# A change to a kernel

A Trainium2 kernel in raw Bass. Each change is traced through the code before it is run; then its result is given, and at the end why.

## The kernel

This version passes the check below. Parts that the changes do not touch are left out, as marked.

~~~python
from contextlib import ExitStack
import concourse.bass as bass
from concourse import mybir
ALU = mybir.AluOpType
ACT = mybir.ActivationFunctionType
AX = mybir.AxisListType
F32 = mybir.dt.float32
BF16 = mybir.dt.bfloat16
I32 = mybir.dt.int32
U32 = mybir.dt.uint32
P = 128
EPS = 1e-5
CONV_B, BG_F, BG_I, FORGET, CONV_W, LN_G, LN_B, COND, CENT, SMALL = 0, 3, 6, 9, 12, 24, 32, 40, 42, 50
def ge(eng, sem, value):
    if isinstance(value, int) and value <= 0:
        return
    eng.wait_ge(sem, value)
def ge_apart(eng, sem, value, passed):
    ge(eng, sem, value)
    if not isinstance(value, int):
        eng.sem_inc(passed, 1)
def adaln_block_kernel(nc, x_d, WiT_d, WgT_d, WoT_d, small_d, w1_d, b1_d, w2_d, b2_d, wmod_d, out_d):
    B, T, D = x_d.shape
    HID = WgT_d.shape[0]
    E, _, F = w1_d.shape
    TC = 256
    NC = T // TC
    NJ = TC // P
    NI = B * NJ
    NT = B * T // P
    HH = HID - P
    FJ = F // P
    G = 3
    NP = NT + E - 1
# ... lines 35 to 40 stand in the diff
    with ctx:
        def sb(name, shape, dt=F32):
            return ctx.enter_context(nc.sbuf_tensor(name, shape, dt))
        def ps(name):
# ... lines 45 to 51 stand in the diff
        WgD = sb("WgD", [P, 2, P])
        WoA = sb("WoA", [P, D])
        WoH = sb("WoH", [P, D])
        WoAg = sb("WoAg", [P, B, D])
        WoHg = sb("WoHg", [P, D])
        small = sb("small", [P, SMALL])
        wmod = sb("wmod", [P, 6 * D])
        w1 = sb("w1", [P, E * F])
        b2B = sb("b2B", [P, E * D])
# ... lines 61 to 72 stand in the diff
        siluB = sb("siluB", [P, B, P])
        modT = sb("modT", [P, 4])
        gaB = sb("gaB", [P, B, D])
        sbB = sb("sbB", [P, B, D])
        cbB = sb("cbB", [P, B, D])
        gbB = sb("gbB", [P, B, D])
        gbdiff = sb("gbdiff", [P, D])
        mtmp = sb("mtmp", [P, 2, B, D])
        decay = sb("decay", [P, 5, G])
        bgh = sb("bgh", [P, 2 * G])
        xs = sb("xs", [P, NC, NI, D])
        up = sb("up", [P, G, 3 + T])
# ... lines 85 to 88 left out
        st = sb("st", [P, 3, NI, 6])
        mv = sb("mv", [P, 3, NI, 2])
        ve = sb("ve", [P, 3, NI])
        rs = sb("rs", [P, 3, NI])
        tf = sb("tf", [P, G, TC])
        ti = sb("ti", [P, G, TC])
        av = sb("av", [P, G, TC])
        bt = sb("bt", [P, G, TC])
        vx = sb("vx", [P, G, TC])
        hh = sb("hh", [P, G, TC])
        hc = sb("hc", [P, G])
# ... lines 100 to 132 stand in the diff
        t1 = sb("t1", [P, 2, D])
        xT = sb("xT", [P, P])[:, :]
        ta = sb("ta", [P, 2])
        al = sb("al", [P, 2])
# ... lines 137 to 139 left out
        psM = [ps(f"psM{g}") for g in range(G)]
        psA = ps("psA")
        psO = [ps("psO0"), ps("psO1")]
        psH, psHT, psY = psM[0], psM[1], [psO[0], psO[1]]
        s_small, s_wmod, s_wi, s_wg, s_wo = sem("small_in"), sem("wmod_in"), sem("wi_in"), sem("wg_in"), sem("wo_in")
        s_x = [sem(f"x{c}_in") for c in range(NC)]
        s_ew, s_out = sem("experts_in"), sem("out_written")
        s_id0, s_const, s_zero, s_iota = sem("ident_zeroed"), sem("ident"), sem("zeroed"), sem("iotas")
        s_cond, s_silu, s_siluB, s_mod, s_modev = sem("cond_tanh"), sem("silu"), sem("siluB"), sem("mod_mm"), sem("mod_copied")
        s_prep, s_dexp, s_decay, s_wog, s_wgd = sem("prep"), sem("decay_exp"), sem("decay"), sem("wo_gated"), sem("wg_diag")
        s_st = [sem(f"ln{n}_stats") for n in range(3)]
        s_mv = [sem(f"ln{n}_mean_var") for n in range(3)]
        s_ve = [sem(f"ln{n}_var_eps") for n in range(3)]
        s_rs = [sem(f"ln{n}_rstd") for n in range(3)]
        s_n1, s_xt, s_hT = sem("n1"), sem("x_turned"), sem("hT")
# ... lines 155 to 167 stand in the diff
            sem("page_h"), sem("page_h_turned"), sem("page_hT"), sem("page_mm2"))
        s_al, s_t1 = [sem(f"page_alpha{h}") for h in range(2)], [sem(f"page_y{h}") for h in range(2)]
        s_ta, s_gs, s_t2, s_o = sem("page_tanh"), sem("page_gate"), sem("page_yg"), sem("page_out")
        def first_in(c):
            return 0 if c == 0 else NM * c - 6
        def first_gate(c):
# ... lines 174 to 183 stand in the diff
        @block.sync
        def _(sp):
            sp.dma_start(small[:, :], small_d).then_inc(s_small, 16)
            sp.dma_start(wmod[:, :], wmod_d).then_inc(s_wmod, 16)
            def load_x(c):
                for b in range(B):
                    sp.dma_start(xs[:, c, b * NJ:(b + 1) * NJ, :],
                                 x_d[b, c * TC:(c + 1) * TC, :].rearrange("(j p) d -> p j d", p=P)).then_inc(s_x[c], 16)
            load_x(0)
            sp.dma_start(WiT[:, :], WiT_d).then_inc(s_wi, 16)
            sp.dma_start(WgA[:, :], WgT_d[0:P, :]).then_inc(s_wg, 16)
            for b in range(B):
                sp.dma_start(WgH[b * HH:(b + 1) * HH, :], WgT_d[P:HID, :]).then_inc(s_wg, 16)
            sp.dma_start(WoA[:, :], WoT_d[0:P, :]).then_inc(s_wo, 16)
            for b in range(B):
                sp.dma_start(WoH[b * HH:(b + 1) * HH, :], WoT_d[P:HID, :]).then_inc(s_wo, 16)
            for c in range(1, NC):
# ... lines 201 to 223 stand in the diff
            pe.wait_ge(s_silu, 2)
            for n in range(2):
                mm = pe.matmul(psA[:, 2 * n:2 * n + 2], wmod[:, n * D:(n + 1) * D], silu[:, :], start=True, stop=True)
            mm.then_inc(s_mod, 1)
            pe.wait_ge(s_siluB, B)
            for b in range(B):
                pe.matmul(psO[b][:, :], siluB[:, b, :], wmod[:, 2 * D:6 * D], start=True, stop=True).then_inc(s_mod, 1)
            def turn_x(c):
                for b in range(B):
                    ge(pe, s_h2T, 2 * (c - 5) + b + 1)
                    ge(pe, s_n1, NI * c + NJ * (b + 1))
                    for j in range(NJ):
                        mm = pe.transpose(psT[b][:, j * P:(j + 1) * P], n1[:, b * NJ + j, :], ident[:, :])
                    mm.then_inc(s_xt, 1)
            def project(n, parts):
                ge(pe, s_ev, n - G + 1)
                for out, lhsT, rhs, start, stop in parts:
                    mm = pe.matmul(out, lhsT, rhs, start=start, stop=stop, skip_group_check=True)
                mm.then_inc(s_mm, 1)
            def project_in(c):
                ge(pe, s_hT, 2 * c + 2)
                first = first_in(c)
# ... lines 246 to 254 left out
            def project_gates(c):
                ge(pe, s_conv, 9 * c + 9)
                first = first_gate(c)
# ... lines 258 to 269 left out
            def project_out(c):
                ge(pe, s_g, c + 1)
                ge(pe, s_x1, 2 * c)
                for b in range(B):
                    half = slice(b * HH, (b + 1) * HH)
                    for j in range(NJ):
                        out = psO[b][:, j * D:(j + 1) * D]
                        pe.matmul(out, gh[:, b, j * P:(j + 1) * P], WoAg[:, b, :], start=True, stop=False)
                        mm = pe.matmul(out, gh[half, 2, j * P:(j + 1) * P], WoHg[half, :], start=False, stop=True)
                    mm.then_inc(s_op, 1)
            def turn_h2(c):
                for b in range(B):
                    ge(pe, s_h2, 2 * c + b + 1)
                    ge(pe, s_hT, 2 * min(c + 4, NC - 1) + b + 1)
                    for j in range(NJ):
                        mm = pe.transpose(psT[b][:, j * P:(j + 1) * P], h2[:, b * NJ + j, :], ident[:, :])
                    mm.then_inc(s_h2p, 1)
            def affinities(c):
                ge(pe, s_ar, c)
                for b in range(B):
                    ge(pe, s_h2T, 2 * c + b + 1)
                    for j in range(NJ):
                        i = b * NJ + j
# ... lines 293 to 304 stand in the diff
                        pe.wait_ge(s_wgd, 4)
                    project_gates(s)
                if 0 <= s - 1 < NC:
                    if s == 1:
                        pe.wait_ge(s_wog, 3)
# ... lines 310 to 328 stand in the diff
                pe.transpose(psT[0][:, 0:P], pg[:, q, 0:D], ident[:, :]).then_inc(s_pt, 1)
            def up_page(k, e):
                pe.wait_ge(s_pxT, k + 1)
                ge(pe, s_ph, k)
                pe.matmul(psH[:, :], xT, w1[:, bass.ds(e * F, F)], start=True, stop=True).then_inc(s_p1, 1)
            def turn_h(k):
                pe.wait_ge(s_ph, k + 1)
                ge(pe, s_phT, k)
                for j in range(FJ):
                    mm = pe.transpose(psHT[:, j * P:(j + 1) * P], hs[:, j * P:(j + 1) * P], ident[:, :])
                mm.then_inc(s_pht, 1)
            def down_page(k, q, lap, e):
                pe.wait_ge(s_phT, k + 1)
                ge(pe, s_t1[q % 2], HALF * lap + q // 2)
                for j in range(FJ):
# ... lines 344 to 350 stand in the diff
            up_page(0, es[0])
            turn_page(1, 1, 0)
            def page(k, q, lap, es):
                turn_h(k)
                if not isinstance(k, int) or k + 1 < NP:
                    up_page(k + 1, es[q + 1])
                if not isinstance(k, int) or k + 2 < NP:
                    turn_page(k + 2, (q + 2) % RING, lap + (q + 2) // RING)
                down_page(k, q, lap, es[q])
# ... lines 360 to 369 left out
        def _(act):
            act.wait_ge(s_small, 16)
            act.activation(silu[:, :], small[:, COND:COND + B], ACT.Tanh, scale=0.5).then_inc(s_cond, 1)
# ... lines 373 to 381 left out
            def read_in(c):
                for g in range(G):
                    ge(act, s_mm, first_in(c) + g + 1)
                    act.activation(up[:, g, bass.ds(c * TC + 3, TC)], psM[g][:, 0:TC], ACT.Copy).then_inc(s_up, 1)
# ... lines 386 to 390 left out
                for g in range(G):
                    ge(act, s_mm, first_in(c) + 3 + g + 1)
                    act.activation(gg[:, g, tm(c)], psM[g][:, 0:TC], ACT.Gelu).then_inc(s_ev, 1)
# ... lines 394 to 401 left out
            def alpha(c):
# ... lines 403 to 408 left out
                act.activation(tf[:, :, :], av[:, :, :], ACT.Square).then_inc(s_sq, 1)
# ... lines 410 to 418 left out
            for s in range(-2, NC + 2):
# ... lines 420 to 423 left out
                if 0 <= s < NC:
# ... lines 425 to 427 left out
                    if s == 0:
                        act.wait_ge(s_decay, 8)
                        act.wait_ge(s_iota, 1)
# ... lines 431 to 439 left out
            def scale_page(k, e):
                act.wait_ge(s_pt, k + 1)
                ge(act, s_p1, k)
                act.activation(xT, psT[0][:, 0:P], ACT.Identity, bias=small[:, bass.ds(LN_B + e, 1)],
                               scale=small[:, bass.ds(LN_G + e, 1)]).then_inc(s_pxT, 1)
            def page(k, q, lap, es):
                act.wait_ge(s_pht, k + 1)
                ge(act, s_p2, k)
                act.activation(hTs, psHT[:, :], ACT.Relu).then_inc(s_phT, 1)
                if not isinstance(k, int) or k + 2 < NP:
                    scale_page(k + 2, es[q + 2])
# ... lines 451 to 457 stand in the diff
            for k in range(RING):
                page(k, k, 0, es)
            with act.Fori(1, NP // RING) as lap:
                es = experts(act, lap * RING, RING + 2)
                for q in range(RING):
                    page(lap * RING + q, q, lap, es)
            es = experts(act, NP // RING * RING, NP % RING)
            for k in range(NP // RING * RING, NP):
                page(k, k % RING, k // RING, es)
        @block.vector
        def _(dve):
# ... lines 469 to 475 left out
            prep(v.tensor_scalar(decay[:, 0, :], small[:, FORGET:FORGET + G], -1.0, None, ALU.mult))
            prep(v.tensor_tensor(decay[:, 3, :], small[:, FORGET:FORGET + G], decay[:, 0, :], ALU.max))
            prep(v.tensor_scalar(decay[:, 0, :], decay[:, 3, :], -1.0, None, ALU.mult))
            prep(v.tensor_scalar(bgh[:, :], small[:, BG_F:BG_F + 2 * G], 0.5, None, ALU.mult))
            prep(v.tensor_scalar(decay[:, 3, :], small[:, FORGET:FORGET + G], 0.0, -4.0, ALU.max, ALU.mult))
            v.wait_ge(s_cond, 1)
            v.scalar_tensor_tensor(out=silu[:, :], in0=silu[:, :], scalar=1.0, in1=small[:, COND:COND + B],
                                   op0=ALU.add, op1=ALU.mult).then_inc(s_silu, 1)
            v.wait_ge(s_silu, 1)
            v.tensor_scalar(silu[:, :], silu[:, :], 0.5, None, ALU.mult).then_inc(s_silu, 1)
# ... lines 486 to 492 stand in the diff
            v.tensor_scalar(modT[:, 2:4], psA[:, 2:4], 1.0, None, ALU.add).then_inc(s_modev, 1)
            def ln_stats(n, c, tile):
                for i in range(NI):
                    v.bn_stats(st[:, n, i, :], tile(i)).then_inc(s_st[n], 1)
                ge_apart(v, s_st[n], NI * c + NI, s_passed[0])
                for i in range(NI):
                    v.bn_aggr(mv[:, n, i, :], st[:, n, i, :]).then_inc(s_mv[n], 1)
            def ln_out(n, c, tile, out, done):
                ge(v, s_rs[n], c + 1)
                for i in range(NI):
                    v.tensor_scalar(out(i), tile(i), mv[:, n, i, 0:1], rs[:, n, i:i + 1], ALU.subtract,
                                    ALU.mult).then_inc(done, 1)
            def conv(c):
                ge(v, s_ev, first_in(c) + 3)
                ge(v, s_up, 3 * c + 3)
                for n in range(1, 4):
                    for g in range(G):
                        ge(v, s_conv, 9 * c + 3 * n + g - 5)
                        w = CONV_W + 3 * (3 - n) + g
                        v.scalar_tensor_tensor(out=uc[:, c % 3, g, :], in0=up[:, g, bass.ds(c * TC + 3 - n, TC)],
                                               scalar=small[:, w:w + 1], in1=uc[:, c % 3, g, :], op0=ALU.mult,
                                               op1=ALU.add).then_inc(s_conv, 1)
            def residual(c):
                for b in range(B):
                    ge(v, s_op, 2 * c + b + 1)
                    xb = xs[:, c, b * NJ:(b + 1) * NJ, :].rearrange("p j d -> p (j d)")
                    v.tensor_tensor(xb, xb, psO[b][:, 0:NJ * D], ALU.add).then_inc(s_x1, 1)
                v.wait_ge(s_x1, 2 * c + 2)
            def modulated(c):
                ge(v, s_h2p, 2 * c)
# ... lines 523 to 533 stand in the diff
                v.scalar_tensor_tensor(out=vx[:, :, :], in0=ti[:, :, :], scalar=1.0, in1=bt[:, :, :],
                                       op0=ALU.add, op1=ALU.mult).then_inc(s_v, 1)
            def recur(c):
                ge(v, s_xin, c + 1)
                ge(v, s_g, c)
                for g in range(G):
                    if isinstance(c, int) and c == 0:
                        first = 0.0
                    else:
                        first = hc[:, g:g + 1]
                        if g == 0:
                            ge(v, s_carry, c)
                    v.tensor_tensor_scan(hh[:, g, :], av[:, g, :], vx[:, g, :], first, ALU.mult,
                                         ALU.add).then_inc(s_scan, 1)
                ge(v, s_scan, 3 * c + 3)
                v.tensor_copy(hc[:, :], hh[:, :, TC - 1]).then_inc(s_carry, 1)
            def route(c):
                ge(v, s_aff, c + 1)
# ... lines 552 to 558 stand in the diff
                v.tensor_tensor(oh[:, 1, :, :], oh[:, 0, :, :], bc(iotaE[:, :], NI), ALU.mult).then_inc(s_rt, 1)
                ge(v, s_rt, 3 * c + 2)
                v.tensor_reduce(em[:, :], oh[:, 1, :, :], AX.X, ALU.min).then_inc(s_rt, 1)
                ge(v, s_rt, 3 * c + 3)
                for b in range(B):
                    v.tensor_tensor(O[:, b, bass.ds(c * NJ, NJ), :], bc(iotaE[:, :], NJ),
                                    em[:, b * NJ:(b + 1) * NJ].unsqueeze(2).to_broadcast([P, NJ, E]),
                                    ALU.is_equal).then_inc(s_O, 1)
            def gates_of_modulation():
                for b in range(B):
# ... lines 569 to 572 left out
                    v.tensor_copy(gbB[:, b, :], psO[b][:, 3 * D:4 * D]).then_inc(s_modev, 1)
# ... lines 574 to 583 left out
                v.scalar_tensor_tensor(out=WoAg[:, :, :], in0=gaB[:, :, :], scalar=0.5, in1=bc(WoA[:, :], B),
                                       op0=ALU.mult, op1=ALU.mult).then_inc(s_wog, 1)
                for b in range(B):
                    half = slice(b * HH, (b + 1) * HH)
                    v.scalar_tensor_tensor(out=WoHg[half, :], in0=WoH[half, :], scalar=0.5, in1=gaB[half, b, :],
                                           op0=ALU.mult, op1=ALU.mult).then_inc(s_wog, 1)
            def decays():
# ... lines 591 to 601 left out
                prep(v.tensor_tensor(s, z, s2, ALU.mult))
                prep(v.tensor_tensor(s2, s, s, ALU.mult))
                prep(v.tensor_scalar(acc, s2, 1.0 / 17, 1.0 / 15, ALU.mult, ALU.add))
                done = 0
                for n in (13, 11, 9, 7, 5, 3, 1):
                    v.tensor_tensor(acc, acc, s2, ALU.mult).then_inc(s_decay, 1)
                    done += 1
                    v.wait_ge(s_decay, done)
                    prep(v.tensor_scalar(acc, acc, 1.0 / n, None, ALU.add))
# ... lines 611 to 641 stand in the diff
                if s == 0:
                    gates_of_modulation()
            tb = [0]
            def tab(ins):
# ... lines 646 to 703 stand in the diff
                v.tensor_tensor(hs, psH[:, :], b1B[:, bass.ds(e * F, F)], ALU.add).then_inc(s_ph, 1)
            def page(k, q, lap, es):
# ... lines 706 to 729 stand in the diff
            for k in range(RING):
                page(k, k, 0, es)
            with v.Fori(1, NP // RING) as lap:
                es = experts(v, lap * RING, RING + 1)
                for q in range(RING):
                    page(lap * RING + q, q, lap, es)
            es = experts(v, NP // RING * RING, NP % RING)
            for k in range(NP // RING * RING, NP):
                page(k, k % RING, k // RING, es)
        @block.gpsimd
        def _(pool):
            g = pool
            g.memset(ident[:, :], 0.0).then_inc(s_id0, 1)
            g.memset(below[:, :], 1.0)
# ... lines 744 to 750 stand in the diff
            g.affine_select(out=ident[:, :], in_=ident[:, :], compare_op=ALU.not_equal, fill=1.0, base=0,
                            pattern=[[-1, P]], channel_multiplier=1).then_inc(s_const, 1)
            def rstd(n, c):
                ge_apart(g, s_mv[n], NI * c + NI, s_passed[1])
                g.tensor_scalar(ve[:, n, :], mv[:, n, :, 1], EPS, None, ALU.add).then_inc(s_ve[n], 1)
                ge(g, s_ve[n], c + 1)
                g.tensor_tensor(rs[:, n, :], ve[:, n, :], mhalf[:, :], ALU.pow).then_inc(s_rs[n], 1)
            def modulate(c):
                for b in range(B):
                    ge(g, s_n2, NI * c + NJ * (b + 1))
                    hb = h2[:, b * NJ:(b + 1) * NJ, :]
                    g.tensor_tensor(hb, hb, bc(cbB[:, b, :], NJ), ALU.mult).then_inc(s_h2m, 1)
            def shift(c):
                for b in range(B):
                    ge(g, s_h2m, 2 * c + b + 1)
# ... lines 766 to 777 stand in the diff
                g.tensor_scalar(bt[:, :, :], tf[:, :, :], -1.0, 1.0, ALU.mult, ALU.add).then_inc(s_y, 1)
            def rec_input(c):
                ge(g, s_v, c + 1)
                g.tensor_tensor(vx[:, :, :], vx[:, :, :], uc[:, c % 3, :, :], ALU.mult).then_inc(s_xin, 1)
            def gated(c):
                ge(g, s_scan, 3 * c + 3)
                ge(g, s_op, 2 * c)
                g.tensor_tensor(gh[:, :, :], gg[:, :, tm(c)], hh[:, :, :], ALU.mult).then_inc(s_g, 1)
            rstd(0, 0)
# ... lines 787 to 838 stand in the diff
    import numpy as _np
    import concourse.bacc as _bacc
    from concourse.bass_utils import run_bass_kernel_spmd as _run
    a = {n: _np.asarray(v) for n, v in inputs.items()}
    def groups(v):
        return _np.stack([v[:P], v[:P], _np.concatenate([v[P:], v[P:]])], axis=1)
# ... lines 845 to 864 left out
~~~

## The check

Each version is built for the chip and then run in the instruction-level simulator with its race detector on. The run must end, and the outputs must be finite and agree with the reference within bounds. A version can fail by a data race, a semaphore race, a deadlock, NaN or inf, wrong values, a read of memory that it has not written, or a refusal by the build. The simulator fills memory that was never written with NaN and refuses most reads of bytes that still belong to an earlier tile. The race detector takes semaphore waits and drains, with what follows from them, as order. Queue order serves between TensorE's matmuls and transposes, except in the row-tile case below; on another engine it does not order a compute instruction's write after an earlier compute instruction's read, whatever the distance. It also counts as data races, when nothing orders them, two engines on one PSUM bank and 32-partition quadrant, reads included; two matmuls from different row tiles of one tiling mode into one bank and quadrant; and two Pool instructions in which different Q7 cores both read or both write the same 16 partitions, the cores being counted from each operand's start partition. A wait on an engine's compute instruction covers its earlier compute instructions. Most reads of SBUF or PSUM bytes last written under another tensor's name are refused, padding included.

## Change 1, to the kernel above

~~~diff
--- before.py
+++ after.py
@@ -35,6 +35,7 @@
     RING = 6
     HALF = RING // 2
     PAY = 2 * D + 4
+    REG = B * T + P
     NM = 4 * G
     assert B == 2 and HH == 64 and D == P and T % TC == 0 and (NP - 3) % RING == 0
     ctx = ExitStack()
@@ -45,7 +46,7 @@
             return ctx.enter_context(nc.psum_tensor(name, [P, 512], F32))
         def sem(name):
             return ctx.enter_context(nc.semaphore(name))
-        rows_d = nc.dram_tensor("rows_d", [B * T, PAY], F32, kind="Internal").ap()
+        rows_d = nc.dram_tensor("rows_d", [E * REG + (E - 1) * P, PAY], F32, kind="Internal").ap()
         WiT = sb("WiT", [P, 2 * HID])
         WgA = sb("WgA", [P, 2 * HID])
         WgH = sb("WgH", [P, 2 * HID])
@@ -61,12 +62,11 @@
         ident = sb("ident", [P, P])
         below = sb("below", [P, P], BF16)
         ones = sb("ones", [P, P], BF16)
-        onesf = sb("onesf", [P, NT * E])
+        onesf = sb("onesf", [P, E])
         iotaE = sb("iotaE", [P, E])
-        iotaS = sb("iotaS", [P, P])
         iotaP = sb("iotaP", [P, NP])
-        iotaT = sb("iotaT", [P, NT])
-        part1 = sb("part1", [P, 1])
+        zeros = sb("zeros", [P, P])
+        empty = sb("empty", [P, PAY])
         epsc = sb("epsc", [P, 1])
         mhalf = sb("mhalf", [P, NI])
         silu = sb("silu", [P, B])
@@ -100,33 +100,26 @@
         gh = sb("gh", [P, G, TC])
         h2 = sb("h2", [P, NI, D])
         h2T = sb("h2T", [P, NI, P])
-        pay = sb("pay", [P, NI, PAY])
+        pay = sb("pay", [P, 2, NI, PAY])
         am = sb("am", [P, NI])
         oh = sb("oh", [P, 2, NI, E])
         em = sb("em", [P, NI])
         O = sb("O", [P, B, NC * NJ, E], BF16)
         w2 = up[:, :, :].rearrange("p g t -> p (g t)")[:, 0:E * F]
         b1B = gg[:, :, :].rearrange("p g t -> p (g t)")[:, 0:E * F]
-        tot = tf[:, 0, 0:NT * E]
-        cum = tf[:, 1, 0:NT * E]
-        posb = ti[:, 0, 0:NT * E]
-        posO = ti[:, 1, 0:NT * E]
-        s8 = sb("s8", [P, 8, E])
+        base = sb("base", [P, E])
+        place = sb("place", [P, NI * E])
+        placef = sb("placef", [P, NI])
+        placei = sb("placei", [P, 2, NI], U32)
+        s8 = sb("s8", [P, 4, E])
         s8i = sb("s8i", [P, 2, E], I32)
-        pos = sb("pos", [P, 3, NT])
-        posi = sb("posi", [P, 3, NT], I32)
-        slotA = sb("slotA", [P, NT, P], BF16)
-        pageF = sb("pageF", [P, NT, NP], BF16)
-        pageR = sb("pageR", [P, NT, 2, NP], BF16)
-        ends = vx[:, :, :].rearrange("p g t -> p (g t)")[:, 0:NP * E].rearrange("p (n e) -> p n e", e=E)
-        val = sb("val", [P, 4, NP])
-        gidx = sb("gidx", [P, NP], U32)
-        sidx = sb("sidx", [P, NP], U32)
-        isb1 = sb("isb1", [P, NP])
-        eof = sb("eof", [P, NP])
+        freei = sb("freei", [P, E], I32)
+        ends = sb("ends", [P, NP, E])
+        endw = sb("endw", [P, NP, E])
+        eof = sb("eof", [P, 2, NP])
         eoi = sb("eoi", [P, NP], I32)
+        rowi = sb("rowi", [P, NP], I32)
         pg = sb("pg", [P, RING, PAY])
-        gix = sb("gix", [P, RING], U32)
         six = sb("six", [P, RING], U32)
         og = sb("og", [P, RING, D])
         gs = sb("gs", [P, 2, D])
@@ -155,13 +148,15 @@
         s_mm, s_ev = sem("proj_mm"), sem("proj_read")
         s_up, s_conv, s_a, s_sq, s_y, s_beta = sem("u_copied"), sem("conv"), sem("alpha"), sem("alpha_sq"), sem("one_less_sq"), sem("beta")
         s_v, s_xin, s_scan, s_carry, s_g = sem("gated_beta"), sem("rec_in"), sem("scan"), sem("carry"), sem("gelu_h")
+        s_rank, s_place, s_dest, s_ids = sem("ranks_mm"), sem("place_steps"), sem("destinations"), sem("token_numbers")
         s_op, s_x1, s_n2, s_h2m, s_h2 = sem("wo_mm"), sem("x1"), sem("n2"), sem("h2_scaled"), sem("h2")
         s_rm, s_r, s_xn = sem("gb_h2"), sem("resid"), sem("xn")
         s_h2p, s_h2T, s_aff, s_am, s_ar = sem("h2_turned"), sem("h2T"), sem("aff_mm"), sem("aff_max"), sem("aff_read")
-        s_rt, s_O, s_row = sem("route_steps"), sem("onehot"), sem("rows_written")
-        s_cnt, s_tab, s_tabA, s_idx, s_tabs = sem("counts_mm"), sem("table_steps"), sem("slot_onehots"), sem("index_mm"), sem("tables")
+        s_rt, s_O, s_row = sem("route_steps"), sem("onehot"), [sem(f"rows_written{h}") for h in range(2)]
+        s_dummy, s_free = sem("empty_pages_written"), sem("free_rows")
+        s_tab, s_tabs = sem("table_steps"), sem("tables")
         s_passed = [sem(f"{e}_passed") for e in ("dve", "pool", "sp")]
-        s_gix, s_six = sem("gather_index"), sem("scatter_index")
+        s_six = sem("scatter_index")
         s_gat = [sem(f"gathered{q}") for q in range(RING)]
         s_sct = [sem(f"scattered{q}") for q in range(RING)]
         s_pt, s_pxT, s_p1, s_ph, s_pht, s_phT, s_p2 = (sem("page_turned"), sem("page_xT"), sem("page_mm1"),
@@ -174,10 +169,12 @@
             return first_in(c + 1) + 6 if c + 1 < NC else first_in(c) + NM
         def tm(s):
             return bass.ds(s * TC, TC)
+        def table(eng, tab, k, n, top):
+            return nc.values_load_multi_w_load_instructions(
+                tab[0:1, bass.ds(k, n)], engines=[eng.engine], min_val=0, max_val=top,
+                skip_runtime_bounds_check_because="the counts that the tables are made of add up to the tokens")[1]
         def experts(eng, k, n):
-            return nc.values_load_multi_w_load_instructions(
-                eoi[0:1, bass.ds(k, n)], engines=[eng.engine], min_val=0, max_val=E - 1,
-                skip_runtime_bounds_check_because="counts are at least 0 and the tables take the minimum with E - 1")[1]
+            return table(eng, eoi, k, n, E - 1)
         def bc(ap, n):
             return ap.unsqueeze(1).to_broadcast([P, n, ap.shape[-1]])
         block = ctx.enter_context(nc.Block())
@@ -201,23 +198,39 @@
                 load_x(c)
             sp.dma_start(w1[:, :].rearrange("d (e f) -> d e f", e=E), w1_d.rearrange("e d f -> d e f")).then_inc(s_ew, 16)
             sp.dma_start(b2B[:, :], b2_d.partition_broadcast(P)).then_inc(s_ew, 16)
-            def store_rows(c):
-                ge_apart(sp, s_xn, NI * c + NI, s_passed[2])
-                ge_apart(sp, s_r, 2 * c + 2, s_passed[2])
-                ge_apart(sp, s_rt, 3 * c + 1, s_passed[2])
-                for b in range(B):
-                    sp.dma_start(rows_d[bass.ds(b * T + c * TC, TC), :].rearrange("(j p) d -> p j d", p=P),
-                                 pay[:, b * NJ:(b + 1) * NJ, :]).then_inc(s_row, 16)
-            for c in range(NC - 2):
-                store_rows(c)
+            sp.wait_ge(s_iota, 2)
+            for k in range(E - 1):
+                sp.dma_start(rows_d[E * REG + k * P:E * REG + (k + 1) * P, :], empty[:, :]).then_inc(s_dummy, 16)
             sp.wait_ge(s_conv, 9 * NC)
             sp.dma_start(w2.rearrange("p (n d) -> p n d", d=D),
                          w2_d.rearrange("e (j p) d -> p (e j) d", p=P)).then_inc(s_ew, 16)
             sp.wait_ge(s_g, NC)
             sp.dma_start(b1B, b1_d.partition_broadcast(P)).then_inc(s_ew, 16)
-            for c in range(NC - 2, NC):
-                store_rows(c)
-            sp.wait_ge(s_row, 16 * B * NC)
+            sp.wait_ge(s_free, 1)
+            free = table(sp, freei, 0, E, E * REG - P)
+            for e in range(E):
+                sp.dma_start(rows_d[bass.ds(free[e], P), :], empty[:, :]).then_inc(s_dummy, 16)
+            def fetch(k, q, row):
+                sp.dma_start(pg[:, q, :], rows_d[bass.ds(row, P), :]).then_inc(s_gat[q], 16)
+            sp.wait_ge(s_dummy, 16 * (2 * E - 1))
+            for h in range(2):
+                sp.wait_ge(s_row[h], 16 * NT // 2)
+            sp.wait_ge(s_tabs, 2)
+            starts = table(sp, rowi, 0, RING, E * REG + (E - 2) * P)
+            for k in range(RING):
+                fetch(k, k, starts[k])
+            with sp.Fori(1, NP // RING) as lap:
+                starts = table(sp, rowi, lap * RING, RING, E * REG + (E - 2) * P)
+                for q in range(RING):
+                    ge_apart(sp, s_o, lap * RING - RING + q + 1, s_passed[2])
+                    ge_apart(sp, s_six, lap * RING - RING + q + 1, s_passed[2])
+                    fetch(lap * RING + q, q, starts[q])
+            first = NP // RING * RING
+            starts = table(sp, rowi, first, NP % RING, E * REG + (E - 2) * P)
+            for k in range(first, NP):
+                sp.wait_ge(s_o, k - RING + 1)
+                sp.wait_ge(s_six, k - RING + 1)
+                fetch(k, k % RING, starts[k - first])
         @block.tensor
         def _(pe):
             pe.wait_ge(s_wmod, 16)
@@ -293,12 +306,27 @@
                         mm = pe.matmul(psA[:, i * E:(i + 1) * E], h2T[:, i, :], small[:, CENT:CENT + E],
                                        start=True, stop=True)
                 mm.then_inc(s_aff, 1)
+            def ranks(c):
+                ge(pe, s_O, 2 * c + 2)
+                ge(pe, s_place, 4 * c)
+                onehot = lambda i: O[:, i // NJ, c * NJ + i % NJ, :]
+                for i in range(NI + 1):
+                    out = psA[:, (NI + i) * E:(NI + i + 1) * E]
+                    for n in range(i):
+                        mm = pe.matmul(out, ones[:, :], onehot(n), start=(n == 0), stop=(n == NI - 1))
+                    if i < NI:
+                        mm = pe.matmul(out, below[:, :], onehot(i), start=(i == 0), stop=True)
+                mm.then_inc(s_rank, 1)
             pe.wait_ge(s_const, 1)
-            for s in range(-2, NC + 2):
+            for s in range(-2, NC + 3):
                 if 0 <= s + 1 < NC:
                     if s < 0:
                         pe.wait_ge(s_wi, 16)
                     project_in(s + 1)
+                if s >= 3:
+                    if s == 3:
+                        pe.wait_ge(s_iota, 2)
+                    ranks(s - 3)
                 if 0 <= s < NC:
                     if s == 0:
                         pe.wait_ge(s_wg, 48)
@@ -310,19 +338,9 @@
                     project_out(s - 1)
                 if s + 2 < NC:
                     turn_x(s + 2)
-                if s >= 2:
+                if 0 <= s - 2 < NC:
                     turn_h2(s - 2)
                     affinities(s - 2)
-            onehots = O[:, :, :, :].rearrange("p b t e -> p (b t e)")
-            pe.wait_ge(s_O, 2 * NC)
-            pe.matmul(psM[0][:, 0:NT * E], below[:, :], onehots, start=True, stop=True).then_inc(s_cnt, 1)
-            pe.matmul(psM[1][:, 0:NT * E], ones[:, :], onehots, start=True, stop=True).then_inc(s_cnt, 1)
-            for t in range(NT):
-                if t % 8 == 0:
-                    pe.wait_ge(s_tabA, t + 8)
-                mm = pe.matmul(psM[2][:, 0:2 * NP], slotA[:, t, :], pageR[:, t, :, :].rearrange("p a n -> p (a n)"),
-                               start=(t == 0), stop=(t == NT - 1))
-            mm.then_inc(s_idx, 1)
             def turn_page(k, q, lap):
                 pe.wait_ge(s_gat[q], 16 * (lap + 1))
                 ge(pe, s_pxT, k)
@@ -344,7 +362,7 @@
                     mm = pe.matmul(psY[q % 2][:, 0:D], hTs[:, j * P:(j + 1) * P], w2[:, bass.ds(e * F + j * D, D)],
                                    start=(j == 0), stop=(j == FJ - 1))
                 mm.then_inc(s_p2, 1)
-            pe.wait_ge(s_tabs, 3)
+            pe.wait_ge(s_tabs, 1)
             pe.wait_ge(s_ew, 64)
             turn_page(0, 0, 0)
             es = experts(pe, 0, RING + 1)
@@ -451,7 +469,7 @@
                 act.wait_ge(s_gat[q], 16 * (lap + 1))
                 ge(act, s_al[q % 2], HALF * lap + q // 2)
                 act.activation(ta[:, q % 2:q % 2 + 1], pg[:, q, 2 * D:2 * D + 1], ACT.Tanh, scale=0.5).then_inc(s_ta, 1)
-            act.wait_ge(s_tabs, 3)
+            act.wait_ge(s_tabs, 1)
             es = experts(act, 0, RING + 2)
             scale_page(0, es[0])
             scale_page(1, es[1])
@@ -486,7 +504,7 @@
             v.wait_ge(s_silu, 2)
             v.wait_ge(s_iota, 1)
             for b in range(B):
-                v.tensor_scalar(siluB[:, b, :], iotaS[:, :], 0.0, silu[:, b:b + 1], ALU.mult,
+                v.tensor_scalar(siluB[:, b, :], zeros[:, :], 0.0, silu[:, b:b + 1], ALU.mult,
                                 ALU.add).then_inc(s_siluB, 1)
             v.wait_ge(s_mod, 1)
             v.tensor_copy(modT[:, 0:2], psA[:, 0:2]).then_inc(s_modev, 1)
@@ -523,11 +541,11 @@
                 ge(v, s_rm, 2 * c)
                 ln_out(1, c, lambda i: xs[:, c, i, :], lambda i: h2[:, i, :], s_n2)
             def rows(c):
-                ge(v, s_row, 16 * B * c)
-                ln_out(2, c, lambda i: h2[:, i, :], lambda i: pay[:, i, 0:D], s_xn)
+                ge(v, s_row[c % 2], 16 * NI * (c // 2))
+                ln_out(2, c, lambda i: h2[:, i, :], lambda i: pay[:, c % 2, i, 0:D], s_xn)
                 for b in range(B):
                     ge(v, s_rm, 2 * c + b + 1)
-                    rb = pay[:, b * NJ:(b + 1) * NJ, D:2 * D]
+                    rb = pay[:, c % 2, b * NJ:(b + 1) * NJ, D:2 * D]
                     v.tensor_tensor(rb, rb, xs[:, c, b * NJ:(b + 1) * NJ, :], ALU.add).then_inc(s_r, 1)
             def gate_input(c):
                 ge(v, s_beta, c + 1)
@@ -552,7 +570,7 @@
                 aff = psA[:, 0:NI * E].rearrange("p (i e) -> p i e", e=E)
                 v.tensor_reduce(am[:, :], aff, AX.X, ALU.max).then_inc(s_am, 1)
                 ge(v, s_am, c + 1)
-                v.tensor_copy(pay[:, :, 2 * D], am[:, :]).then_inc(s_rt, 1)
+                v.tensor_copy(pay[:, c % 2, :, 2 * D], am[:, :]).then_inc(s_rt, 1)
                 v.tensor_tensor(oh[:, 0, :, :], aff, am[:, :].unsqueeze(2).to_broadcast([P, NI, E]),
                                 ALU.is_equal).then_inc(s_ar, 1)
                 ge(v, s_ar, c + 1)
@@ -611,31 +629,49 @@
                 prep(v.tensor_tensor(acc, acc, s, ALU.mult))
                 v.scalar_tensor_tensor(out=acc, in0=acc, scalar=-8.0, in1=decay[:, 3, :], op0=ALU.mult,
                                        op1=ALU.add).then_inc(s_decay, 1)
-            for s in range(-2, NC + 2):
+            def places(c):
+                ge(v, s_rank, c + 1)
+                by_e = lambda a: a.rearrange("p (i e) -> p i e", e=E)
+                v.tensor_tensor(by_e(place[:, :]), by_e(psA[:, NI * E:2 * NI * E]), bc(base[:, :], NI),
+                                ALU.add).then_inc(s_place, 1)
+                v.wait_ge(s_place, 4 * c + 1)
+                v.tensor_tensor(base[:, :], base[:, :], psA[:, 2 * NI * E:(2 * NI + 1) * E], ALU.add).then_inc(s_place, 1)
+                by_t = place[:, :].rearrange("p (b j e) -> p b j e", b=B, e=E)
+                v.tensor_tensor(by_t, by_t, O[:, :, bass.ds(c * NJ, NJ), :], ALU.mult).then_inc(s_place, 1)
+                v.wait_ge(s_place, 4 * c + 3)
+                v.tensor_reduce(placef[:, :], by_e(place[:, :]), AX.X, ALU.add).then_inc(s_place, 1)
+                v.wait_ge(s_place, 4 * c + 4)
+                ge(v, s_row[c % 2], 16 * NI * (c // 2))
+                v.tensor_copy(placei[:, c % 2, :], placef[:, :]).then_inc(s_dest, 1)
+            for s in range(-2, NC + 3):
                 ahead = lambda i: xs[:, s + 2, i, :]
                 if 0 <= s - 1 < NC:
                     gate_input(s - 1)
-                if s >= 2:
+                if 0 <= s - 2 < NC:
                     modulated(s - 2)
                 if s + 2 < NC:
                     v.wait_ge(s_x[s + 2], 32)
                     ln_stats(0, s + 2, ahead)
                 if 0 <= s + 1 < NC:
                     conv(s + 1)
+                if s >= 3:
+                    if s == 3:
+                        v.wait_ge(s_iota, 2)
+                    places(s - 3)
                 if 0 <= s - 1 < NC:
                     recur(s - 1)
-                if s >= 2:
+                if 0 <= s - 2 < NC:
                     ge(v, s_h2, 2 * (s - 2) + 2)
                     ln_stats(2, s - 2, lambda i: h2[:, i, :])
                 if s + 2 < NC:
                     ge(v, s_xt, 2 * (s + 2))
                     ln_out(0, s + 2, ahead, lambda i: n1[:, i, :], s_n1)
-                if s >= 2:
+                if 0 <= s - 2 < NC:
                     rows(s - 2)
                 if 0 <= s - 1 < NC:
                     residual(s - 1)
                     ln_stats(1, s - 1, lambda i: xs[:, s - 1, i, :])
-                if s >= 2:
+                if 0 <= s - 2 < NC:
                     route(s - 2)
                 if s == -2:
                     decays()
@@ -646,58 +682,24 @@
                 ins.then_inc(s_tab, 1)
                 tb[0] += 1
                 v.wait_ge(s_tab, tb[0])
-            def et(ap):
-                return ap.rearrange("p (e t) -> p e t", e=E)
-            def te(ap):
-                return ap.rearrange("p (t e) -> p e t", e=E)
-            v.wait_ge(s_cnt, 2)
-            v.wait_ge(s_iota, 2)
-            tab(v.tensor_copy(et(tot), te(psM[1][:, 0:NT * E])))
-            tab(v.tensor_tensor_scan(cum, onesf[:, :], tot, 0.0, ALU.mult, ALU.add))
-            end = cum.rearrange("p (e t) -> p e t", e=E)[:, :, NT - 1]
-            count, pages, pend, shift, low = (s8[:, n, :] for n in range(5))
-            v.tensor_copy(low[:, 1:E], end[:, 0:E - 1]).then_inc(s_tab, 1)
-            tab(v.memset(low[:, 0:1], 0.0))
-            tb[0] += 1
-            v.wait_ge(s_tab, tb[0])
-            tab(v.tensor_tensor(count, end, low, ALU.subtract))
-            tab(v.tensor_scalar(s8i[:, 0, :], count, float(P - 1), None, ALU.add))
+            v.tensor_copy(freei[:, :], base[:, :]).then_inc(s_free, 1)
+            pages, pend, wide = (s8[:, n, :] for n in range(3))
+            tab(v.tensor_scalar(s8i[:, 0, :], base[:, :], float(P - 1), None, ALU.add))
             tab(v.tensor_scalar(s8i[:, 1, :], s8i[:, 0, :], 7, None, ALU.logical_shift_right))
             tab(v.tensor_copy(pages, s8i[:, 1, :]))
-            tab(v.tensor_tensor_scan(pend, onesf[:, 0:E], pages, 0.0, ALU.mult, ALU.add))
-            tab(v.tensor_tensor(shift, pend, pages, ALU.subtract))
-            tab(v.scalar_tensor_tensor(out=shift, in0=shift, scalar=float(P), in1=low, op0=ALU.mult, op1=ALU.subtract))
-            tab(v.tensor_tensor(posb, cum, tot, ALU.subtract))
-            tab(v.tensor_tensor(et(posb), et(posb), shift.unsqueeze(2).to_broadcast([P, E, NT]), ALU.add))
-            tab(v.tensor_tensor(et(posb), et(posb), te(psM[0][:, 0:NT * E]), ALU.add))
-            tab(v.tensor_tensor(et(posO), et(posb), te(O[:, :, :, :].rearrange("p b t e -> p (b t e)")), ALU.mult))
-            tab(v.tensor_reduce(pos[:, 0, :], posO.rearrange("p (e t) -> p t e", e=E), AX.X, ALU.add))
-            tab(v.tensor_copy(posi[:, 0, :], pos[:, 0, :]))
-            tab(v.tensor_scalar(posi[:, 1, :], posi[:, 0, :], 7, None, ALU.logical_shift_right))
-            tab(v.tensor_scalar(posi[:, 2, :], posi[:, 0, :], P - 1, None, ALU.bitwise_and))
-            tab(v.tensor_copy(pos[:, 1:3, :], posi[:, 1:3, :]))
-            tab(v.tensor_tensor(pageF[:, :, :], bc(iotaP[:, :], NT),
-                                pos[:, 1, :].unsqueeze(2).to_broadcast([P, NT, NP]), ALU.is_equal))
-            tab(v.tensor_scalar(pageR[:, :, 0, :], pageF[:, :, :], part1[:, :], None, ALU.mult))
-            tab(v.tensor_tensor(pageR[:, :, 1, :], pageF[:, :, :],
-                                iotaT[:, :].unsqueeze(2).to_broadcast([P, NT, NP]), ALU.mult))
-            for t in range(NT):
-                v.tensor_scalar(slotA[:, t, :], iotaS[:, :], pos[:, 2, t:t + 1], None, ALU.is_equal).then_inc(s_tabA, 1)
-            tab(v.tensor_tensor(ends, iotaP[:, :].unsqueeze(2).to_broadcast([P, NP, E]),
+            tab(v.scalar_tensor_tensor(out=pages, in0=iotaE[:, :], scalar=-float(REG // P), in1=pages, op0=ALU.mult,
+                                       op1=ALU.add))
+            tab(v.tensor_scalar(pages, pages, -float(E * (REG // P)), None, ALU.add))
+            tab(v.tensor_tensor_scan(pend, onesf[:, :], pages, 0.0, ALU.mult, ALU.add))
+            tab(v.tensor_tensor(ends[:, :, :], iotaP[:, :].unsqueeze(2).to_broadcast([P, NP, E]),
                                 pend.unsqueeze(1).to_broadcast([P, NP, E]), ALU.is_ge))
-            tab(v.tensor_reduce(eof[:, :], ends, AX.X, ALU.add))
-            tab(v.tensor_scalar(eof[:, :], eof[:, :], float(E - 1), None, ALU.min))
-            v.tensor_copy(eoi[:, :], eof[:, :]).then_inc(s_tabs, 1)
-            v.wait_ge(s_idx, 1)
-            tab(v.tensor_copy(val[:, 0, :], psM[2][:, 0:NP]))
-            tab(v.scalar_tensor_tensor(out=val[:, 1, :], in0=psM[2][:, NP:2 * NP], scalar=float(P), in1=val[:, 0, :],
-                                       op0=ALU.mult, op1=ALU.add))
-            tab(v.tensor_scalar(val[:, 2, :], val[:, 1, :], -1.0, 0.0, ALU.add, ALU.max))
-            v.tensor_copy(gidx[:, :], val[:, 2, :]).then_inc(s_tabs, 1)
-            tab(v.tensor_scalar(val[:, 3, :], val[:, 1, :], 0.0, float(2 * B * T), ALU.is_equal, ALU.mult))
-            tab(v.tensor_tensor(val[:, 3, :], val[:, 3, :], val[:, 2, :], ALU.add))
-            tab(v.tensor_scalar(isb1[:, :], val[:, 2, :], float(T), None, ALU.is_ge))
-            v.tensor_copy(sidx[:, :], val[:, 3, :]).then_inc(s_tabs, 1)
+            tab(v.tensor_reduce(eof[:, 0, :], ends[:, :, :], AX.X, ALU.add))
+            v.tensor_scalar(eoi[:, :], eof[:, 0, :], float(E - 1), None, ALU.min).then_inc(s_tabs, 1)
+            tab(v.tensor_scalar(wide, pages, -float(P), float(REG), ALU.mult, ALU.add))
+            tab(v.tensor_tensor(endw[:, :, :], ends[:, :, :], wide.unsqueeze(1).to_broadcast([P, NP, E]), ALU.mult))
+            tab(v.tensor_reduce(eof[:, 1, :], endw[:, :, :], AX.X, ALU.add))
+            v.scalar_tensor_tensor(out=rowi[:, :], in0=iotaP[:, :], scalar=float(P), in1=eof[:, 1, :], op0=ALU.mult,
+                                   op1=ALU.add).then_inc(s_tabs, 1)
             def bias_h(k, e):
                 v.wait_ge(s_p1, k + 1)
                 ge(v, s_pht, k)
@@ -706,24 +708,23 @@
                 if not isinstance(k, int) or k + 1 < NP:
                     bias_h(k + 1, es[q + 1])
                 two = q % 2
-                v.tensor_scalar(gs[:, two, :], gbdiff[:, :], isb1[:, bass.ds(k, 1)], None, ALU.mult).then_inc(s_gs, 1)
+                v.wait_ge(s_gat[q], 16 * (lap + 1))
+                v.scalar_tensor_tensor(out=gs[:, two, :], in0=gbdiff[:, :], scalar=pg[:, q, 2 * D + 2:2 * D + 3],
+                                       in1=gbB[:, 0, :], op0=ALU.mult, op1=ALU.add).then_inc(s_gs, 1)
                 v.wait_ge(s_ta, k + 1)
                 v.tensor_scalar(al[:, two:two + 1], ta[:, two:two + 1], 1.0, 0.5, ALU.add, ALU.mult).then_inc(s_al[two], 1)
-                v.wait_ge(s_gs, 2 * k + 1)
-                v.tensor_tensor(gs[:, two, :], gs[:, two, :], gbB[:, 0, :], ALU.add).then_inc(s_gs, 1)
                 e = es[q]
                 v.wait_ge(s_p2, k + 1)
                 v.tensor_tensor(t1[:, two, :], psY[two][:, 0:D], b2B[:, bass.ds(e * D, D)], ALU.add).then_inc(s_t1[two], 1)
                 v.wait_ge(s_t1[two], HALF * lap + q // 2 + 1)
-                v.wait_ge(s_gs, 2 * k + 2)
+                v.wait_ge(s_gs, k + 1)
                 v.wait_ge(s_al[two], HALF * lap + q // 2 + 1)
                 v.scalar_tensor_tensor(out=t1[:, two, :], in0=t1[:, two, :], scalar=al[:, two:two + 1],
                                        in1=gs[:, two, :], op0=ALU.mult, op1=ALU.mult).then_inc(s_t2, 1)
                 v.wait_ge(s_t2, k + 1)
                 ge(v, s_sct[q], 16 * lap)
-                v.wait_ge(s_gat[q], 16 * (lap + 1))
                 v.tensor_tensor(og[:, q, :], t1[:, two, :], pg[:, q, D:2 * D], ALU.add).then_inc(s_o, 1)
-            v.wait_ge(s_tabs, 3)
+            v.wait_ge(s_tabs, 1)
             v.wait_ge(s_ew, 64)
             es = experts(v, 0, RING + 1)
             bias_h(0, es[0])
@@ -744,7 +745,7 @@
             g.memset(up[:, :, 0:3], 0.0)
             g.memset(WgD[:, :, :], 0.0).then_inc(s_zero, 1)
             g.memset(ones[:, :], 1.0)
-            g.iota(iotaS[:, :], pattern=[[1, P]], base=0, channel_multiplier=0, allow_small_or_imprecise_dtypes=True)
+            g.memset(zeros[:, :], 0.0)
             g.memset(epsc[:, :], 1e-6)
             g.memset(mhalf[:, :], -0.5).then_inc(s_iota, 1)
             g.wait_ge(s_id0, 1)
@@ -766,12 +767,23 @@
                     hb = h2[:, b * NJ:(b + 1) * NJ, :]
                     g.tensor_tensor(hb, hb, bc(sbB[:, b, :], NJ), ALU.add).then_inc(s_h2, 1)
             def gate_h2(c):
-                ge(g, s_row, 16 * B * c)
+                ge(g, s_row[c % 2], 16 * NI * (c // 2))
                 rstd(2, c)
                 for b in range(B):
                     ge(g, s_h2, 2 * c + b + 1)
-                    g.tensor_tensor(pay[:, b * NJ:(b + 1) * NJ, D:2 * D], h2[:, b * NJ:(b + 1) * NJ, :],
+                    g.tensor_tensor(pay[:, c % 2, b * NJ:(b + 1) * NJ, D:2 * D], h2[:, b * NJ:(b + 1) * NJ, :],
                                     bc(gbB[:, b, :], NJ), ALU.mult).then_inc(s_rm, 1)
+                    g.iota(pay[:, c % 2, b * NJ:(b + 1) * NJ, 2 * D + 1], pattern=[[P, NJ]], base=b * T + c * TC,
+                           channel_multiplier=1, allow_small_or_imprecise_dtypes=True).then_inc(s_ids, 1)
+            def dispatch(c, tiles):
+                ge(g, s_ids, 2 * c + 2)
+                ge(g, s_xn, NI * c + NI)
+                ge(g, s_r, 2 * c + 2)
+                ge(g, s_rt, 3 * c + 1)
+                ge(g, s_dest, c + 1)
+                for i in tiles:
+                    g.indirect_dma_start(out=rows_d, out_offset=bass.IndirectOffsetOnAxis(
+                        ap=placei[:, c % 2, i:i + 1], axis=0), in_=pay[:, c % 2, i, :], in_offset=None).then_inc(s_row[c % 2], 16)
             def one_less_square(c):
                 ge(g, s_sq, c + 1)
                 ge(g, s_v, c)
@@ -787,52 +799,52 @@
             g.wait_ge(s_zero, 1)
             g.affine_select(out=below[:, :], in_=below[:, :], compare_op=ALU.is_gt, fill=0.0, base=0,
                             pattern=[[1, P]], channel_multiplier=-1)
-            g.memset(pay[:, :, 2 * D + 1:PAY], 0.0)
+            g.memset(pay[:, :, :, 2 * D + 3], 0.0)
+            for b in range(B):
+                g.memset(pay[:, :, b * NJ:(b + 1) * NJ, 2 * D + 2], float(b))
+            g.memset(empty[:, 0:2 * D + 1], 0.0)
+            g.memset(empty[:, 2 * D + 2:PAY], 0.0)
+            g.memset(empty[:, 2 * D + 1:2 * D + 2], float(2 * B * T))
             g.iota(iotaE[:, :], pattern=[[1, E]], base=-E, channel_multiplier=0, allow_small_or_imprecise_dtypes=True)
             g.iota(iotaP[:, :], pattern=[[1, NP]], base=0, channel_multiplier=0, allow_small_or_imprecise_dtypes=True)
-            g.iota(iotaT[:, :], pattern=[[1, NT]], base=0, channel_multiplier=0, allow_small_or_imprecise_dtypes=True)
-            g.iota(part1[:, :], pattern=[[0, 1]], base=1, channel_multiplier=1, allow_small_or_imprecise_dtypes=True)
+            g.iota(base[:, :], pattern=[[REG, E]], base=0, channel_multiplier=0, allow_small_or_imprecise_dtypes=True)
             g.memset(onesf[:, :], 1.0).then_inc(s_iota, 1)
-            for s in range(-1, NC + 2):
+            for s in range(-1, NC + 3):
                 if 0 <= s - 1 < NC:
                     rec_input(s - 1)
-                if s >= 2:
+                if 0 <= s - 2 < NC:
                     modulate(s - 2)
                     shift(s - 2)
                 if s + 2 < NC:
                     rstd(0, s + 2)
+                if s >= 3:
+                    dispatch(s - 3, range(0, NI // 2))
                 if 0 <= s - 1 < NC:
                     gated(s - 1)
-                if s >= 2:
-                    gate_h2(s - 2)
+                if s >= 3:
+                    dispatch(s - 3, range(NI // 2, NI))
                 if 0 <= s < NC:
                     one_less_square(s)
+                if 0 <= s - 2 < NC:
+                    gate_h2(s - 2)
                 if 0 <= s - 1 < NC:
                     rstd(1, s - 1)
-            def gather(k, q):
-                g.tensor_copy(gix[:, q:q + 1], gidx[:, bass.ds(k, 1)]).then_inc(s_gix, 1)
-                ge_apart(g, s_gix, k + 1, s_passed[1])
-                g.indirect_dma_start(out=pg[:, q, :], out_offset=None, in_=rows_d,
-                                     in_offset=bass.IndirectOffsetOnAxis(ap=gix[:, q:q + 1], axis=0)).then_inc(s_gat[q], 16)
-            def scatter(k, q):
-                g.tensor_copy(six[:, q:q + 1], sidx[:, bass.ds(k, 1)]).then_inc(s_six, 1)
+            def scatter(k, q, lap):
+                ge_apart(g, s_gat[q], 16 * (lap + 1), s_passed[1])
+                ge_apart(g, s_sct[q], 16 * lap, s_passed[1])
+                g.tensor_copy(six[:, q:q + 1], pg[:, q, 2 * D + 1:2 * D + 2]).then_inc(s_six, 1)
                 g.wait_ge(s_six, k + 1)
                 ge_apart(g, s_o, k + 1, s_passed[1])
                 g.indirect_dma_start(out=out_d, out_offset=bass.IndirectOffsetOnAxis(ap=six[:, q:q + 1], axis=0),
                                      in_=og[:, q, :], in_offset=None, bounds_check=B * T - 1,
                                      oob_is_err=False).then_inc(s_sct[q], 16)
-            g.wait_ge(s_tabs, 3)
-            g.wait_ge(s_row, 16 * B * NC)
             for k in range(RING):
-                gather(k, k)
-            with g.Fori(0, NP // RING - 1) as lap:
+                scatter(k, k, 0)
+            with g.Fori(1, NP // RING) as lap:
                 for q in range(RING):
-                    scatter(lap * RING + q, q)
-                    gather(lap * RING + RING + q, q)
-            for k in range(NP // RING * RING - RING, NP):
-                scatter(k, k % RING)
-                if k + RING < NP:
-                    gather(k + RING, k % RING)
+                    scatter(lap * RING + q, q, lap)
+            for k in range(NP // RING * RING, NP):
+                scatter(k, k % RING, k // RING)
             for q in range(RING):
                 g.wait_ge(s_sct[q], 16 * len(range(q, NP, RING)))
 def kernel(**inputs):
~~~

### Trace

1. Hunks in order.
- `REG = B*T + P`; `rows_d` becomes `[E*REG + (E-1)*P, PAY]`.
- SBUF: `pay` gains a parity axis; new `zeros`, `empty`, `base`, `place`, `placef`, `placei`, `freei`, `ends`, `endw`, `rowi`; `slotA`, `pageF`, `pageR`, `gix` go.
- Semaphores: new `s_rank`, `s_place`, `s_dest`, `s_ids`, `s_dummy`, `s_free`, `s_row[0..1]`; `s_cnt`, `s_tabA`, `s_idx`, `s_gix` go.
- SP: `store_rows` goes; `empty` pages are written; `fetch` loads `pg`.
- PE: `ranks` writes `psA`; `s_tabs` wait 3 to 1.
- ACT: `s_tabs` wait 3 to 1.
- DVE: `places`, new tables, `page` reads `pg` column `2D+2`.
- Pool: token iota, `dispatch`, new `scatter`; `gather` goes.

2. Shapes. D=P=128, TC=256, NJ=2, NI=4, PAY=260. `CENT, SMALL = 42, 50` gives E=8. NT = 4·NC. T is not printed; T=2048 gives NC=8, NT=32, NP=39, (39-3)%6=0, REG=4224=33·128. These numbers are used below.

3. `psA` bank, PE against DVE. `affinities` writes columns 0:32 and `ranks` columns 32:72 of one bank. The Trainium skill, PSUM — Partial Sum Buffer, states that two engines on one bank and quadrant collide even at disjoint columns.
- `ranks(c)` waits `s_O >= 2c+2`, the end of `route(c)`, which covers that route's reads. It also waits `s_place >= 4c`, covering `places(c-1)`.
- `places(c)` waits `s_rank >= c+1`, covering `affinities(c)` earlier on PE.
- `route(c)` waits `s_aff >= c+1`; `ranks(c)` follows `route(c)`.
- PE step s runs `ranks(s-3)` and later `affinities(s-2)`. So `affinities(c+1)` follows `ranks(c)`, while DVE step s reads `psA` in `places(c)`. Is that write ordered after those reads? `affinities(c+1)` itself waits `s_ar >= c+1` (from `route(c)`, before `places(c)`) and `s_h2T`.

4. The other waits of the same PE step. Step 3: `project_in(4)`, `ranks(0)`, `project_gates(3)`, `project_out(2)`, `turn_x(5)`, `turn_h2(1)`, `affinities(1)`. `project_out(2)` waits `s_g >= 3`, from Pool `gated(2)`, which waits `s_scan >= 9`, from DVE `recur(2)`. DVE step 3 runs `places(0)` before `recur(2)`, so the chain covers `places(0)`. The same holds up to s=NC=8: `project_out(7)` orders `affinities(6)` after `places(5)`.

5. Step s=NC+1=9. PE runs `ranks(6)`, then `turn_h2(7)` and `affinities(7)`; `s-1=8` fails `< NC`, so no `project_out`, and no `turn_x`. DVE step 9 runs `modulated(7)`, `places(6)`, `ln_stats(2,7)`, `rows(7)`, `route(7)`.
- `turn_h2(7)` waits `s_h2 >= 15, 16`: Pool `shift(7)`, after `modulate(7)`, after `s_n2` from DVE `modulated(7)`. That precedes `places(6)`. On Pool, `dispatch(6)`, which waits `s_dest >= 7`, comes after `shift(7)`.
- `turn_h2(7)` waits `s_hT >= 2*min(11,7)+b+1`, met several steps earlier.
- `affinities(7)` waits `s_ar >= 7`, from `route(6)` in DVE step 8, before `places(6)`.
- `affinities(7)` waits `s_h2T >= 15, 16`. The lines that increment `s_h2T` are left out. The printed DVE step loop has no such copy in any function shown in full; likely it lies in the gaps in ACT.
No printed wait puts `affinities(7)`'s matmuls into `psA[:, 0:32]` after or before `places(6)`'s reads of `psA[:, 32:64]` and `psA[:, 64:72]`. Both use all 128 partitions of one bank. This is an unordered PE write against a DVE read.

6. `ranks` arithmetic. Group i sums `ones` over tiles n<i plus `below` for tile i; group 4 is the total. Each group starts with `start=True` and finishes before the next begins, so clearing the bank's bits harms no open group. For i=4, `mm` is the last `ones` matmul. `s_iota >= 2` covers `ones` and `below`. No accumulation fault shows.

7. `places` on DVE. `s_place` counts 4 per chunk. The `base` update waits `4c+1`, after the read of `base`. The next write of `place` follows the wait `4c+4`. `placef` is rewritten in `places(c+1)` after the copy in `places(c)` read it. The waits `4c+5`, `4c+7` are on later DVE instructions and cover the copy. `placei[c%2]` waits `s_row[c%2] >= 64*(c//2)`: 64 for c=2, 192 for c=7, matching 4 DMAs of 16 per chunk.

8. `pay` and `dispatch`. `rows(c)` and `gate_h2(c)` wait on the same `s_row` value; `route(c)` follows `rows(c)` on DVE. `dispatch(c)` waits `s_ids`, `s_xn`, `s_r`, `s_rt`, `s_dest`. The wait on `s_ids` covers the memsets of columns `2D+2`, `2D+3`. Can `dispatch(c+2)` add to `s_row[c%2]` before a waiter passes? It waits on `s_xn` and `s_dest` of c+2, whose producers passed that wait. SP's final wait is `16*32//2 = 256` = 4 chunks × 64 per parity. The DMAs all write `rows_d` through distinct indices; the Trainium skill does not say how the detector treats indirect destinations.

9. Free rows. `freei` is written after `places(7)` and its wait `s_place >= 32`, so `base` is final. `base[e] = e*REG + count`, at most `8*4224-128`, the `top` given. `empty` covers `free[e]..free[e]+127`, disjoint from dispatched rows and within region e. `fetch` waits `s_dummy >= 240` = 7+8 DMAs and both `s_row`. SP's `s_iota >= 2` covers `empty`.

10. Tables. `base+127 >> 7` = 33e + ceil(count/128). With `iotaE = e-8`, adding -33(e-8) and then -264 leaves ceil(count/128). `rowi = 128k + Σ(REG - 128·pages)` over ended experts, which is e·REG plus the page offset. Surplus pages give `8·REG + 128(k - total)`, with total ≥ 32 and k ≤ 38, so at most 6 pages beyond, within the seven dummies. `eoi` and `rowi` take integer-valued fp32.

11. Page loop. A refill of `pg[q]` for page k waits `s_o` and `s_six >= k-5`. `s_o` comes from DVE after `s_p2` and `s_ta`, covering PE's transpose and ACT's tanh. `s_six` covers Pool's copy. `gs` now takes one increment per page, matching `s_gs >= k+1`; its rewrite follows the wait `s_t2`. `scatter` waits `s_gat[q]` and `s_sct[q]` before rewriting `six`. Empty rows carry id 8192, above `bounds_check` 4095, and are dropped. PE waits `s_gat` after SP, whose fetches depend only on DVE tables and Pool dispatches, so no cycle appears.

12. Weighing. Steps 6 to 11 close on printed lines. Step 5 does not close: at s=NC+1 the chain `project_out` → `s_g` → `recur` is absent, and `affinities(NC-1)` and `places(NC-2)` touch the `psA` bank with no printed order. That gap holds on every schedule and comes before the page loop. Only the unprinted producer of `s_h2T` could add the order. The forecast is a data race on `psA`.

Verdict before the run: it fails with a data race (chance of passing: 17 in 100).

### Result

The version failed with a data race.

~~~text
PsumBankConflict: PSUM bank conflict (core 0): PE WRITE(psA) and the earlier DVE READ(psA) both use PSUM bank 5, partitions 0-31, and nothing orders them: the earlier instruction is DVE instruction #557 and engine PE is only synchronized with DVE instructions through #555.
Prior Instruction I-3473 : DVE TensorTensor wait:S[place_steps]>=25 out=[dt.float32@base_set:[[8, 128], [1, 8]]] in=[dt.float32@base_set:[[8, 128], [1, 8]], dt.float32@psA_set+64:[[512, 128], [1, 8]]] op=AluOpType.add  update:S[place_steps]++1
Current Instruction I-972 :  PE Matmult wait:S[h2T]>=15 out=[dt.float32@psA_set:[[512, 128], [1, 8]]] in=[dt.float32@small_set+42:[[50, 128], [1, 8]], dt.float32@h2T_set:[[512, 128], [1, 128]]] start_tensor_calc=True stop_tensor_calc=True tile_size=(128, 128) tile_position=(0, 0) 
~~~

## Trying a fix

Step 5 found this fault. Wait `h2T>=15` marks `affinities(7)`; wait `place_steps>=25` and `psA_set+64` mark the `base` update of `places(6)`, DVE #557, increment 26. PE is ordered only through #555. `affinities(c)` must wait for `places(c-1)`'s second increment, `4*c - 2`.

~~~diff
--- before.py
+++ after.py
@@ -300,4 +300,5 @@
             def affinities(c):
                 ge(pe, s_ar, c)
+                ge(pe, s_place, 4 * c - 2)
                 for b in range(B):
                     ge(pe, s_h2T, 2 * c + b + 1)
~~~

For c=7 the wait is 26, the completion of the last `psA` read in `places(6)`; for c=0 it is skipped. No cycle arises: `places(c-1)` needs `ranks(c-1)`, which PE issues earlier in that step, and `route(c)` comes later on DVE. Later `s_place` increments follow in DVE order. The main remaining risk is the page loop, fetches and tables, which the first fault may have hidden. Chance of passing: 80 in 100.

The patched version passed the check.

The run confirms that the wait in `affinities` removes the conflict and that no second fault shows; the patched version was not run on a chip. The patch cures the fault. For c=1 to 6 the chain through `project_out` already gave this order, so the wait adds order only at c=7. It gives up no safe overlap and no part of the change.

## Why change 1 failed

The check counts unordered accesses by two engines to one PSUM bank and quadrant as a race, whatever the columns, so every reader of `psA` must be ordered against each PE write there. In the original kernel `route` was the only reader of `psA` in the step loop's printed lines. `ge(pe, s_ar, c)` covered it, and the counts went to `psM`.

A run on a chip would be harmed if the accesses overlapped (not run). The Trainium skill, PSUM — Partial Sum Buffer, says such a collision raises an error and mostly gives the reader wrong data.

The trace in hindsight. Steps 4 and 5 decided it and hold: the chain through `project_out` covers the middle steps and ends before `affinities(7)`.

Step 11's words that the fetches "depend only on DVE tables and Pool dispatches" are too narrow: the first fetches also wait on `s_dummy`, and the refills wait on `s_o` and `s_six`. Those refill waits name page k-6, so there is still no cycle.

Step 2 assumed T=2048. The waits 25 and 15 in the message fit NC=8.

Step 5 left open the producer of `s_h2T`, which is not printed, and guessed ACT. The message shows that this wait does not order the matmul after #557, since PE is synchronized with DVE only through #555.

Step 8 left open how the detector treats indirect writes to `rows_d`. The patched version keeps `dispatch` unchanged and passes, so the simulator accepts them; on the chip this is not run. The trace named no second fault, and the run of the patched version showed none.

To carry over. When a change adds a reader to a PSUM bank that another engine writes in a skewed loop, check the order on the last trips, where guards such as `0 <= s - 1 < NC` drop the waits that ordered the middle trips indirectly.
